# A change to a kernel

A Trainium2 kernel in raw Bass. Each change is traced through the code before it is run; then its result is given, and at the end why.

## The inputs

From the reference program:

~~~python
kernel_name = 'mk_flamingo_gated_d1_seqx_r4_3ae2ac'
~~~

The reference program's inputs, by name, type and shape:

~~~text
x: float32 [8, 512, 256]
ctx_1024: float32 [8, 512, 256]
g_xattn: float32 [1]
g_ffn: float32 [1]
L0_xattn_Wq: float32 [256, 256]
L0_xattn_bq: float32 [256]
L0_xattn_Wk: float32 [256, 256]
L0_xattn_bk: float32 [256]
L0_xattn_Wv: float32 [256, 256]
L0_xattn_bv: float32 [256]
L0_xattn_Wo: float32 [256, 256]
L0_xattn_bo: float32 [256]
L0_ffn_clip_x: float32 [1]
L0_ffn_clip_down: float32 [1]
L0_ffn_w_gate: float32 [704, 256]
L0_ffn_w_up: float32 [704, 256]
L0_ffn_w_down: float32 [256, 704]
~~~

## The kernel

This version passes the check below. Parts that the changes do not touch are left out, as marked.

~~~python
from contextlib import ExitStack
import concourse.bass as bass
from concourse import mybir
F32 = mybir.dt.float32
BF16 = mybir.dt.bfloat16
ALU = mybir.AluOpType
ACT = mybir.ActivationFunctionType
AX = mybir.AxisListType
RMAX = bass.bass_isa.ReduceOp.max
P = 128
B, S, D, H = 8, 512, 256, 16
DK = D // H
NC = S // P
DC = D // P
CT = B * P
BANK = 512
I = 704
IC = (I + P - 1) // P
IL = I - (IC - 1) * P
EPS = 1e-5
QMAX = 127.0
MAGIC = 12582912.0
LOWEST = -3.0e38
K_PARTS = (0, 0, 1, 1, 2, 2, 0, 1)
Q_PARTS = (0, 1, 0, 1, 0, 1, 2, 2)
K_WRITTEN = (0, 1, 2, 3, 4)
Q_WRITTEN = (0, 1, 2, 3, 6)
WRITES = len(K_WRITTEN)
K_COPIED = ((5, 4, 1), (6, 0, 1), (7, 2, 1))
Q_COPIED = ((4, 0, 2), (7, 6, 1))
def row_copies(is_q, c):
    return [(is_q, c, *rows) for rows in (K_COPIED, Q_COPIED)[is_q]]
EARLY_COPIES = row_copies(0, 0) + row_copies(1, 0) + row_copies(0, 1) + row_copies(0, 2)
LATE_COPIES = row_copies(0, 3) + row_copies(1, 1) + row_copies(1, 2) + row_copies(1, 3)
LATE_EVERY = 8
def copy_rows(sp, k_stack, q_stack, what, k_copied, q_copied):
    is_q, c, dst, src, n = what
    stack, done = (q_stack, q_copied[c]) if is_q else (k_stack, k_copied[c])
    sp.dma_start(stack[c, :, dst * DK:(dst + n) * DK, :].rearrange("h d x -> h (d x)"),
                 stack[c, :, src * DK:(src + n) * DK, :].rearrange("h d x -> h (d x)")).then_inc(done, 16)
def bcast_rows(vec, n):
    return vec.rearrange("(a n) -> a n", a=1).to_broadcast([P, n])
def add_identity(pool, tile, value, done):
    pool.memset(tile, 0.0).then_inc(done, 1)
    pool.wait_ge(done, 1)
    pool.affine_select(out=tile, in_=tile, compare_op=ALU.not_equal, fill=value, base=0,
                       pattern=[[-1, P]], channel_multiplier=1).then_inc(done, 1)
class Chain:
    def __init__(self, eng, sem):
        self.eng, self.sem, self.n = eng, sem, 0
    def __call__(self, ins):
        self.n += 1
        ins.then_inc(self.sem, 1)
        self.eng.wait_ge(self.sem, self.n)
KRING = 4
NT = NC * B
# ... lines 57 to 68 stand in the diff
    x_v = x.rearrange("b (c p) d -> c p b d", p=P)
    c_v = ctx_in.rearrange("b (c p) d -> c p b d", p=P)
    UB, PSLOTS = 3, 4
    with ExitStack() as es:
        def sb(name, shape, dt=F32):
            return es.enter_context(nc.sbuf_tensor(name, shape, dt))
        ident = sb("ident", [P, P])
# ... lines 76 to 78 left out
        xT = sb("xT", [P, 2, DC, CT])
        cT = sb("cT", [P, 2, DC, CT])
# ... lines 81 to 85 left out
        parts = sb("parts", [P, GB, 3, CT], BF16)
# ... lines 87 to 98 left out
        tmp = sb("tmp", [P, B])
        w_max = sb("w_max", [P, 2 * IC + DC])
        w_inv = sb("w_inv", [P, 2 * IC + DC])
        psT = es.enter_context(nc.psum_tensor("psT", [P, 2, BANK], F32))
        psP = es.enter_context(nc.psum_tensor("psP", [P, PSLOTS, BANK], F32))
        psV = es.enter_context(nc.psum_tensor("psV", [P, 2, BANK], F32))
        s = {n: sem(n) for n in (
# ... lines 106 to 112 stand in the diff
        UN = 8
        GROUPS = 2 * DC
        START = ((4,), (5,), (6,), (7, 8), (9, 10), (11, 12), (13, 14), (15,))
        def group(c, g):
            return (g // DC, g % DC) if c == 0 else (g % 2, g // 2)
        def turns(c, i):
            if c == 0:
                return START[i]
            return ((c + 1) * TR + i,) if c + 1 < NC else ()
# ... lines 122 to 132 stand in the diff
            return B // 2 + i // 2 if c == 1 and i % 2 else None
        def written_before(u):
            for i in range(GB):
                yield i, 16 * WRITES * len(range(i, u, GB))
        with nc.Block() as block:
            @block.sync
            def _(sp):
# ... lines 140 to 147 left out
                for dst, src in ((bk_s, bk), (bq_s, bq)):
                    for dc in range(DC):
                        sp.dma_start(dst[:, dc:dc + 1], src[dc * P:(dc + 1) * P].rearrange("(h d o) -> d h o", d=DK, o=1),
# ... lines 151 to 155 left out
                for i, w in enumerate((wg, wu)):
# ... lines 157 to 160 left out
                for c in range(NC):
# ... lines 162 to 165 left out
                    for g in range(GROUPS):
                        m, dc = group(c, g)
                        u = c * GROUPS + g
                        sp.wait_ge(s["part2_ready"], 2 * (u + 1))
                        sp.wait_ge(s["part3_ready"], 2 * (u + 1))
                        stack, plan, written = ((k_stack, K_PARTS, K_WRITTEN), (q_stack, Q_PARTS, Q_WRITTEN))[m]
                        h0 = dc * (H // DC)
                        for r in written:
                            sp.dma_start(stack[c, h0:h0 + H // DC, r * DK:(r + 1) * DK, :].rearrange("h d x -> d h x"),
                                         parts[:, u % GB, plan[r], :]).then_inc(stacked[u % GB], 16)
# ... lines 176 to 182 stand in the diff
            def _(pool):
# ... lines 184 to 190 stand in the diff
                    col = slice(n * BANK, (n + 1) * BANK)
# ... lines 192 to 197 stand in the diff
            def _(pe):
                def turn(k):
                    c, w = k // TR, k % TR
                    if w < TR // 2:
                        src = cb
                        if w == 0:
                            pe.wait_ge(c_loaded[c % 2], 16 * (c // 2 + 1))
                    else:
                        src = xb
# ... lines 207 to 215 left out
                    for j in range(4):
                        last = nc.tensor.transpose(psT[:, k % 2, j * P:(j + 1) * P],
                                                   src[:, c % 2, bg * 4 + j, dc * P:(dc + 1) * P], ident[:])
                    last.then_inc(s["transposed"], 1)
                def project(c, i):
                    (m, dc), n = group(c, i // 2), i % 2
                    u = c * UN + i
                    w_p, copied = ((wk_p, "c_copied"), (wq_p, "x_copied"))[m]
                    aT = (cT, xT)[m][:, c % 2]
                    if n == 0:
                        if c == 0:
                            pe.wait_ge(s["w_permuted"], m + 1)
                        pe.wait_ge(s[copied], (c + 1) * TR // 2)
                    if u >= PSLOTS:
                        pe.wait_ge(s["rest_ready"], u - PSLOTS + 1)
                    for kc in range(DC):
                        last = nc.tensor.matmul(psP[:, u % PSLOTS, :], w_p[:, kc, dc * P:(dc + 1) * P],
                                                aT[:, kc, n * BANK:(n + 1) * BANK],
                                                start=kc == 0, stop=kc == DC - 1)
                    last.then_inc(s["projected"], 1)
                def project_v(v):
# ... lines 237 to 241 left out
                    for j in range(2):
                        b = 2 * b2 + j
                        for kc in range(DC):
                            last = nc.tensor.matmul(psV[:, v % 2, j * D:(j + 1) * D],
                                                    cT[:, c % 2, kc, b * P:(b + 1) * P], wv_s[:, kc, :],
                                                    start=kc == 0, stop=kc == DC - 1)
# ... lines 248 to 254 stand in the diff
                    else:
                        pe.wait_ge(s["x_copied"], NC * TR // 2)
                    rows = P if t % IC < IC - 1 else IL
                    for dc in range(DC):
                        if t < 2 * IC:
                            last = nc.tensor.transpose(psT[:, t % 2, :].bitcast(BF16)[:, dc * P:dc * P + rows],
                                                       wrq[0:rows, t, dc * P:(dc + 1) * P], ident_b[0:rows, 0:rows])
                        else:
                            i = (t - 2 * IC) * P
                            last = nc.tensor.transpose(psT[0:rows, t % 2, :].bitcast(BF16)[:, dc * P:(dc + 1) * P],
                                                       drq[:, dc, i:i + rows], ident_b[:])
                    last.then_inc(s["w_turned"], 1)
# ... lines 267 to 269 left out
                for c in range(NC):
                    for i in range(UN):
# ... lines 272 to 276 left out
                        if v_turn(c, i) is not None:
# ... lines 278 to 280 left out
                pe.wait_ge(s["diag_set"], 1)
                pe.wait_ge(s["ones_set"], 1)
                pe.wait_ge(s["w_stored"], 3 * IC)
                for dc in range(DC):
                    last = nc.tensor.matmul(psT[:, 0, dc * P:(dc + 1) * P], ones[:], diag[:, dc, :], start=True, stop=True)
                last.then_inc(s["wd_row_ready"], 1)
            @block.scalar
            def _(act):
# ... lines 289 to 291 left out
                def copy_ctx(k):
                    c, w = k // TR, k % TR
                    if c >= 2 and w == 0:
                        act.wait_ge(s["projected"], (c - 1) * UN)
                        act.wait_ge(s["v_projected"], (c - 1) * B // 2)
                    act.wait_ge(s["transposed"], k + 1)
                    nc.scalar.activation(cT[:, c % 2, w // 2, (w % 2) * BANK:(w % 2 + 1) * BANK],
                                         psT[:, k % 2, :], ACT.Copy).then_inc(s["c_copied"], 1)
                def store_weights(t):
                    act.wait_ge(s["w_turned"], t + 1)
                    rows = P if t % IC < IC - 1 else IL
                    if t < 2 * IC:
                        nc.scalar.activation(
                            wT[:, t // IC, :, (t % IC) * P:(t % IC) * P + rows],
                            psT[:, t % 2, :].bitcast(BF16)[:, 0:2 * P].rearrange("p (c n) -> p c n", n=P)[:, :, 0:rows],
                            ACT.Copy).then_inc(s["w_stored"], 1)
                    else:
                        nc.scalar.activation(wd_T[0:rows, t - 2 * IC, :], psT[0:rows, t % 2, :].bitcast(BF16)[:, 0:D],
                                             ACT.Copy).then_inc(s["w_stored"], 1)
                def second_part(u):
                    g, n = u // 2, u % 2
                    act.wait_ge(s["rest_ready"], u + 1)
                    nc.scalar.activation(parts[:, g % GB, 1, n * BANK:(n + 1) * BANK], rest[:, u % UB, :],
                                         ACT.Copy).then_inc(s["part2_ready"], 1)
                act.wait_ge(s["ones_set"], 1)
                nc.scalar.activation(warm[:], ones[:, 0:B], ACT.Sqrt).then_inc(s["warmed"], 1)
                for w_p, w_s, loaded in ((wk_p, wk_s, "wk_loaded"), (wq_p, wq_s, "wq_loaded")):
                    act.wait_ge(s[loaded], 16)
                    nc.scalar.activation(w_p[:].rearrange("p c (e d h) -> p (c e) d h", e=DC, d=DK),
                                         w_s[:].rearrange("p c (e h d) -> p (c e) d h", e=DC, d=DK),
                                         ACT.Copy).then_inc(s["w_permuted"], 1)
# ... lines 323 to 348 left out
                act.wait_ge(s["wd_row_ready"], 1)
                nc.scalar.activation(wd_row[:], psT[:, 0, 0:D], ACT.Copy).then_inc(s["w_stored"], 1)
            @block.vector
            def _(dve):
# ... lines 353 to 363 left out
                def normalise(c):
# ... lines 365 to 371 left out
                    for b in range(B):
                        last = nc.vector.tensor_scalar(xc[:, b, :], xc[:, b, :], mv[:, b, 0:1], rstd[:, b:b + 1],
                                                       ALU.subtract, ALU.mult)
                    last.then_inc(s["xn_ready"], 1)
                def copy_x(k):
                    c, w = k // TR, k % TR - TR // 2
                    if c >= 2 and w == 0:
                        dve.wait_ge(s["projected"], (c - 1) * UN)
# ... lines 380 to 393 left out
                def weight_steps():
                    wstep = Chain(dve, s["w_chain"])
# ... lines 396 to 402 left out
                    for src, _, at, rows, n in regions:
                        last = nc.vector.tensor_reduce(w_max[0:rows, at:at + n], src, AX.X, ALU.max,
                                                       apply_absolute_value=True)
                        yield
                    wstep(last)
                    wstep(nc.vector.tensor_scalar(w_scale[:], w_max[:], 1.0 / QMAX, None, ALU.mult))
                    wstep(nc.vector.reciprocal(w_inv[:], w_scale[:]))
                    for src, _, at, rows, n in regions:
# ... lines 411 to 422 stand in the diff
                                                       w_scale[:, 2 * IC + dc:2 * IC + dc + 1], None, ALU.mult)
                    last.then_inc(s["diag_set"], 1)
                pieces = weight_steps()
                variance(0)
                normalise(0)
                dve.wait_ge(s["b_loaded"], 16 * 2 * DC)
                for c in range(NC):
                    for i in range(UN):
                        (m, dc), n = group(c, i // 2), i % 2
                        u = c * UN + i
                        g = u // 2
                        dve.wait_ge(s["part1_ready"], u + 1)
                        if u >= UB:
                            dve.wait_ge(s["part3_ready"], u - UB + 1)
                        nc.vector.scalar_tensor_tensor(
                            out=rest[:, u % UB, :], in0=psP[:, u % PSLOTS, :], scalar=(bk_s, bq_s)[m][:, dc:dc + 1],
                            in1=parts[:, g % GB, 0, n * BANK:(n + 1) * BANK], op0=ALU.add, op1=ALU.subtract
# ... lines 440 to 443 left out
                        if v_turn(c, i) is not None:
# ... lines 445 to 449 left out
                        for _ in range(weight_pieces(c, i)):
                            next(pieces, None)
                for _ in pieces:
                    pass
                for v in range(B, NC * B // 2):
                    store_v(v)
def maxima(nc, sem, k_stack, q_stack, keep):
    shift, stacked = keep["shift"], keep["stacked"]
    LANES = 2
    GROUPS = B // LANES
# ... lines 460 to 539 stand in the diff
        rows = slice(32 * (b % (B // 2)), 32 * (b % (B // 2) + 1))
        sp.dma_start(rows_out[:, :, b, :].rearrange("a (r p) q -> p (a r) q", p=32),
                     out_s[rows, :].rearrange("p (r b q) -> p r b q", b=2, q=P)[:, :, b // (B // 2), :]).then_inc(stored, 16)
def attend(nc, sem, k_stack, q_stack, out_parts, ffn_small, x_first, keep):
    vpad, shift, ks, qs, out_s = keep["vpad"], keep["shift"], keep["ks"], keep["qs"], keep["out_s"]
    k_loaded, q_loaded, stored = keep["k_loaded"], keep["q_loaded"], keep["stored"]
    HB = B // 2
    STEPS = NC * H
# ... lines 548 to 550 left out
    RING = 22
    PAIRS = H // 2
    QP = P // 2
    SCORES = 3
    def pool_share(i, ending):
        i %= STEPS
        if ending and i >= STEPS - H:
# ... lines 558 to 561 left out
    def shift_at(qc, kc):
        return keep["shift"][:, kc, bass.ds(qc * P, P)].rearrange("p (a q) -> p a q", a=1)
    with ExitStack() as es:
        def sb(name, shape, dt=F32):
            return es.enter_context(nc.sbuf_tensor(name, shape, dt))
        e = sb("e", [P, RING // 2, QP, 2, B, 2])
# ... lines 568 to 570 left out
        minus, zero_w = keep["minus"], keep["zero_w"]
        ps = [es.enter_context(nc.psum_tensor(f"ps_att{i}", [P, BANK], F32)) for i in range(SCORES)]
        recip_v = es.enter_context(nc.psum_tensor("recip_v", [P, BANK], F32))
        acc = es.enter_context(nc.psum_tensor("acc", [P, 4 * BANK], F32))
        (scored, exped, sum_done, recip_ready, recip_copied, pool_scaled, dve_scaled, multiplied,
         gathered, shift_set) = (sem(n) for n in ("scored", "exped", "sum_done", "recip_ready",
                                       "recip_copied", "pool_scaled", "dve_scaled", "multiplied", "gathered", "shift_set"))
        def e_at(g, b0, b1):
            slot = g % RING
# ... lines 580 to 582 left out
        with nc.Block() as block:
            @block.sync
            def _(sp):
                def chunk(qc, first, last):
                    for i in range(STEPS):
# ... lines 588 to 591 left out
                        sp.wait_ge(scored, qc * (2 * STEPS) + (2 * i + 2))
# ... lines 593 to 597 left out
                        if first and nxt and nxt % H == 0:
                            sp.wait_ge(keep["k_copied"][nxt // H], 16 * len(K_COPIED))
                        if not last and i == STEPS - H:
                            sp.wait_ge(keep["q_copied"][qc + 1], 16 * len(Q_COPIED))
# ... lines 602 to 620 left out
                sp.wait_ge(scored, 2 * ALL)
# ... lines 622 to 627 left out
            def _(pe):
                def scores(qc, i, half):
                    kc, h = i // H, i % H
# ... lines 631 to 638 left out
                    if preset(n):
                        pe.wait_ge(shift_set, n // 4 + 1)
# ... lines 641 to 648 left out
                    last.then_inc(scored, 1)
                def times_v(g, half):
                    kc, h = g % STEPS // H, g % H
# ... lines 652 to 685 left out
            @block.scalar
            def _(act):
                def gather(done):
                    act.wait_ge(multiplied, done)
                    nc.scalar.activation(out_s[:], acc[:], ACT.Copy).then_inc(gathered, 1)
                def chunk(qc, first):
                    for i in range(STEPS):
                        if not (first and i < RING):
                            act.wait_ge(multiplied, qc * STEPS + (i - RING + 1))
                        for half in range(2):
                            act.wait_ge(scored, qc * (2 * STEPS) + (2 * i + half + 1))
                            nc.scalar.activation(
                                e_at(qc * STEPS + i, half * HB, (half + 1) * HB).rearrange("p q b i -> p b q i"),
                                ps[(qc * (2 * STEPS) + 2 * i + half) % SCORES][:].rearrange("p (b q i) -> p b q i", b=HB, i=2),
                                ACT.Exp,
                                scale=DK ** -0.5).then_inc(exped, 1)
                            n = qc * (2 * STEPS) + 2 * i + half
                            if preset(n + SCORES):
# ... lines 704 to 710 stand in the diff
                            gather(qc * STEPS)
                chunk(0, True)
                for qc in range(1, NC):
                    chunk(qc, False)
                act.wait_ge(stored, (NC - 1) * 16 * B)
                gather(ALL)
            @block.gpsimd
            def _(pool):
                def chunk(qc, ending):
                    for i in range(STEPS):
                        kc = i // H
                        if i % H == 0:
                            pool.wait_ge(recip_ready, qc * NC + (kc + 1))
                        share = pool_share(i, ending)
                        part = e_at(qc * STEPS + i, 0, share)
                        nc.gpsimd.tensor_tensor(part, part, by_pairs(recip[:, kc % 2, :], share), ALU.mult
                                                ).then_inc(pool_scaled, 1)
                for qc in range(NC - 1):
                    chunk(qc, False)
                chunk(NC - 1, True)
            @block.vector
            def _(dve):
                def scale(g, ending=False):
                    kc = g % STEPS // H
                    share = pool_share(g, ending)
                    part = e_at(g, share, B)
                    nc.vector.tensor_tensor(part, part, by_pairs(recip_v[:, (kc % 2) * P:(kc % 2 + 1) * P], B - share),
                                            ALU.mult).then_inc(dve_scaled, 1)
                SUMS = PAIRS + 1
                def chunk(qc):
                    for i in range(STEPS):
                        kc, h = i // H, i % H
                        g = qc * STEPS + i
                        region = g // H
                        if g >= SLAG:
                            if h == SLAG % H:
                                dve.wait_ge(recip_copied, (g - SLAG) // H + 1)
                            scale(g - SLAG)
# ... lines 749 to 756 left out
                        if h == H - 1:
# ... lines 758 to 762 left out
                            if region >= 2:
                                dve.wait_ge(pool_scaled, (region - 1) * H)
                            nc.vector.reciprocal(recip[:, kc % 2, :], summed[:]).then_inc(recip_ready, 1)
# ... lines 766 to 774 left out
def ffn(nc, sem, x, out_parts, out, keep):
# ... lines 776 to 781 left out
    with ExitStack() as es:
        def sb(name, shape, dt=F32):
            return es.enter_context(nc.sbuf_tensor(name, shape, dt))
# ... lines 785 to 797 left out
        s = {n: sem("f_" + n) for n in (
# ... lines 799 to 803 left out
        written = sem("f_written")
        with ExitStack() as e1:
            def sb1(name, shape, dt=F32):
                return e1.enter_context(nc.sbuf_tensor(name, shape, dt))
# ... lines 808 to 817 left out
            with nc.Block() as block:
                @block.sync
                def _(sp):
                    for c in range(NC):
                        if c:
                            sp.dma_start(x2[:, c * B:(c + 1) * B, :], x_v[c]).then_inc(x_loaded[c], 16)
                        else:
                            store_sums(sp, out_parts[NC - 1:NC], keep["out_s"], keep["stored"])
                        if c == 1:
                            sp.wait_ge(keep["stored"], 16 * B * NC)
                            sp.dma_start(oT[:, NC - 1], out_parts[NC - 1].rearrange("(m p) b q -> p m (b q)", p=P)
                                         ).then_inc(keep["o_loaded"][NC - 1], 16)
                @block.gpsimd
                def _(pool):
                    pool.wait_ge(s["bias_ready"], 1)
                    for c in range(NC):
                        pool.wait_ge(x_loaded[c], 16)
                        for half in range(2):
                            t = slice(c * B + half * TB, c * B + (half + 1) * TB)
                            src = x2[:, t, :] if c else keep["x_first"][:, t, :]
                            nc.gpsimd.tensor_tensor(x2[:, t, :], src, bo_g[:].rearrange("p (a n) -> p a n", a=1)
                                                    .to_broadcast([P, TB, D]), ALU.add).then_inc(s["x_biased"], 1)
                    pool.wait_ge(s["x_biased"], 2 * NC)
                    add_identity(pool, ident_b[:], 1.0, s["id_b"])
                    pool.wait_ge(s["xmax_ready"], 1)
                    nc.gpsimd.partition_all_reduce(amax[:, 1:2], amax[:, 0:1], P, RMAX).then_inc(s["xmax_all"], 1)
                @block.tensor
                def _(pe):
                    pe.wait_ge(keep["small_loaded"], 16 * 6)
                    for n in range(NT // 2):
                        c, b2 = n // PAIRS, n % PAIRS
                        if b2 == 0:
                            pe.wait_ge(keep["o_loaded"][c], 16)
                        if n >= 8:
                            pe.wait_ge(s["x2_ready"], n - 7)
                        for j in range(2):
                            b = 2 * b2 + j
                            for m in range(DC):
                                last = nc.tensor.matmul(psY[:, n % 8, j * D:(j + 1) * D], oT[:, c, m, b * P:(b + 1) * P],
                                                        wo_s[:, m, :], start=m == 0, stop=m == DC - 1)
                        last.then_inc(s["y_ready"], 1)
                @block.scalar
                def _(act):
                    act.wait_ge(keep["small_loaded"], 16 * 6)
                    nc.scalar.activation(tanh_g[:], gates[:, 0:2], ACT.Tanh).then_inc(s["tanh_ready"], 1)
                    nc.scalar.activation(minus_exp[:], gates[:, 2:4], ACT.Exp, scale=-1.0).then_inc(s["exp_ready"], 1)
                    act.wait_ge(s["tanh_ready"], 1)
                    def root_of(c):
                        act.wait_ge(s["var_ready"], c + 1)
                        t = slice(c * B, (c + 1) * B)
                        nc.scalar.activation(root[:, t], ve[:, t], ACT.Sqrt).then_inc(s["root_ready"], 1)
                    for c in range(NC):
                        act.wait_ge(s["var_ready"], c + 1)
                        t = slice(c * B, (c + 1) * B)
                        nc.scalar.activation(root[:, t], ve[:, t], ACT.Sqrt).then_inc(s["root_ready"], 1)
                        act.wait_ge(s["shift_ready"], c + 1)
                        for k in range(c * B, (c + 1) * B if c < NC - 1 else c * B + TB):
                            ins = nc.scalar.activation(xn[:, k, :], x2[:, k, :], ACT.Identity, scale=rstd[:, k:k + 1],
                                                       bias=nbias[:, k:k + 1])
                            if k % TB == TB - 1:
                                ins.then_inc(s["xn_ready"], 1)
                    nc.scalar.activation(spare[:], tanh_g[:, 0:1], ACT.Silu)
                @block.vector
                def _(dve):
# ... lines 882 to 950 left out
        with ExitStack() as e2:
# ... lines 952 to 974 left out
            with nc.Block() as block:
                @block.scalar
                def _(act):
                    def rounds(n):
                        blk = xn[:, n * TB:(n + 1) * TB, :]
                        nc.scalar.activation(blk, blk, ACT.Copy, scale=x_scale[:, 2:3], bias=MAGIC).then_inc(s["rounded"], 1)
                    def turned(n):
# ... lines 982 to 984 left out
                        nc.scalar.activation(xqT[:, n % 2], psX[:, n % 2, :].rearrange("p (m t) -> p m t", m=DC),
                                             ACT.Copy).then_inc(s["xqT_ready"], 1)
# ... lines 987 to 989 left out
                    for n in range(NB):
                        for j in range(IC):
                            k = n * IC + j
                            rows = rows_of(j)
# ... lines 994 to 996 left out
                            nc.scalar.activation(sil[0:rows, k % SB, :], psG[0:rows, k % GB, :], ACT.Silu,
                                                 scale=gscale[0:rows, j:j + 1]).then_inc(s["sil_ready"], 1)
                            if j in POOL_J:
# ... lines 1000 to 1002 left out
                                nc.scalar.activation(up[0:rows, m % 2, :], psU[0:rows, k % UB, :], ACT.Copy,
                                                     scale=gscale[0:rows, IC + j:IC + j + 1]).then_inc(s["u_ready"], 1)
# ... lines 1005 to 1009 left out
                def _(dve):
# ... lines 1011 to 1027 left out
                    for n in range(NB):
                        for j in range(IC):
                            k = n * IC + j
                            rows = rows_of(j)
# ... lines 1032 to 1051 left out
                def _(pool):
                    pool.memset(hs[IL:P, :, IC - 1, :], 0.0).then_inc(s["pad_set"], 1)
                    pool.wait_ge(s["pad_set"], 1)
                    for n in range(NB):
                        for j in POOL_J:
                            k = n * IC + j
                            m = counts(k)[1]
                            rows = rows_of(j)
                            pool.wait_ge(s["u_ready"], m + 1)
                            nc.gpsimd.tensor_tensor(hs[0:rows, n, j, :], up[0:rows, m % 2, :], sil[0:rows, k % SB, :],
                                                    ALU.mult).then_inc(s["h_pool"], 1)
                    pool.wait_ge(s["hmax_ready"], 1)
                    nc.gpsimd.partition_all_reduce(amax[:, 3:4], amax[:, 2:3], P, RMAX).then_inc(s["hmax_all"], 1)
                @block.tensor
                def _(pe):
                    def turn(n):
                        pe.wait_ge(s["xq_ready"], n + 1)
                        if n >= 2:
                            pe.wait_ge(s["xqT_ready"], n - 1)
                        for m in range(DC):
                            for t in range(TB):
                                last = nc.tensor.transpose(psX[:, n % 2, m * BANK + t * P:m * BANK + (t + 1) * P],
                                                           xq[:, n % 2, t, m * P:(m + 1) * P], ident_b[:])
                        last.then_inc(s["xq_turned"], 1)
                    turn(0)
                    for n in range(NB):
                        pe.wait_ge(s["xqT_ready"], n + 1)
                        for j in range(IC):
                            if j == 1 and n + 1 < NB:
                                turn(n + 1)
                            rows = rows_of(j)
                            k = n * IC + j
                            if k >= GB:
                                pe.wait_ge(s["sil_ready"], k - GB + 1)
                            for i, dst, slot in ((0, psG, k % GB), (1, psU, k % UB)):
                                if i == 1 and k >= UB:
                                    wait_up(pe, k - UB)
                                for m in range(DC):
                                    last = nc.tensor.matmul(dst[0:rows, slot, :], wT[:, i, m, j * P:j * P + rows],
                                                            xqT[:, n % 2, m, :], start=m == 0, stop=m == DC - 1)
                            last.then_inc(s["gu_ready"], 1)
        with ExitStack() as e3:
# ... lines 1094 to 1096 left out
            with nc.Block() as block:
                @block.scalar
                def _(act):
                    def rounds(n):
                        nc.scalar.activation(hs[:, n], hs[:, n], ACT.Copy, scale=h_scale[:, 2:3], bias=MAGIC
                                             ).then_inc(s["h_rounded"], 1)
                    for n in range(NB):
                        rounds(n)
                        act.wait_ge(s["h_rounded"], n + 1)
                        if n >= 2:
                            act.wait_ge(s["down_ready"], n - 1)
                        nc.scalar.activation(hq[:, n % 2, DVE_H:IC], hs[:, n, DVE_H:IC], ACT.Copy, bias=-MAGIC
                                             ).then_inc(s["hq_act"], 1)
                @block.vector
                def _(dve):
                    HALF = TB // 2
# ... lines 1113 to 1144 left out
                def _(pe):
                    for n in range(NB):
                        pe.wait_ge(s["hq_ready"], n + 1)
                        if n >= 4:
                            pe.wait_ge(s["down_used"], 2 * (n - 3))
                        for t in range(TB):
                            for j in range(IC):
                                rows = P if j < IC - 1 else IL
                                last = nc.tensor.matmul(psD[:, n % 4, t * D:(t + 1) * D], hq[0:rows, n % 2, j, t * P:(t + 1) * P],
                                                        wd_T[0:rows, j, :], start=j == 0, stop=j == IC - 1)
                        last.then_inc(s["down_ready"], 1)
                @block.sync
                def _(sp):
                    for n in range(NB):
                        for half in range(2):
                            sp.wait_ge(s["sum_ready"], 2 * n + half + 1)
                            c, b0 = n * TB // B, n * TB % B + 2 * half
                            t = n * TB + 2 * half
                            sp.dma_start(o_v[c, :, b0:b0 + 2, :], xn[:, t:t + 2, :]).then_inc(written, 16)
                    sp.wait_ge(written, 16 * 2 * NB)
def flamingo_block(nc, x, ctx_in, g_x, g_f, wq, bq, wk, bk, wv, bv, wo, bo, clip_x, clip_d, wg, wu, wd, out):
    k_stack = nc.dram_tensor("k_stack", [NC, H, P, CT], BF16, kind="Internal").ap()
    q_stack = nc.dram_tensor("q_stack", [NC, H, P, CT], BF16, kind="Internal").ap()
    out_parts = nc.dram_tensor("out_parts", [NC, D, B, P], F32, kind="Internal").ap()
    with ExitStack() as ctx:
        def sem(name):
            return ctx.enter_context(nc.semaphore(name))
        def sb(name, shape, dt):
            return ctx.enter_context(nc.sbuf_tensor(name, shape, dt))
# ... lines 1174 to 1176 left out
        at, piece = 0, {}
# ... lines 1178 to 1182 left out
        keep = {
# ... lines 1184 to 1201 left out
            "k_loaded": [sem(f"k_loaded{i}") for i in range(KRING)],
            "q_loaded": [sem(f"q_loaded{h}") for h in range(H)],
            "o_loaded": [sem(f"o_loaded{c}") for c in range(NC)],
            "small_loaded": sem("small_loaded"),
            "x_first": piece["ks"].rearrange("p (b d) -> p b d", d=D),
            "x_loaded": [sem(f"x_again{c}") for c in range(NC)],
            "stored": sem("stored"),
        }
        with ExitStack() as att:
            keep["shift"] = att.enter_context(nc.sbuf_tensor("shift", [P, NC, S], BF16))
            keep["minus"] = att.enter_context(nc.sbuf_tensor("minus", [P, P], BF16))
            keep["zero_w"] = att.enter_context(nc.sbuf_tensor("zero_w", [P, P], BF16))
            keep["stacked"] = [sem(f"stacked{i}") for i in range(GB)]
            keep["first_loaded"] = sem("first_loaded")
            keep["k_copied"] = [sem(f"k_copied{c}") for c in range(NC)]
            keep["q_copied"] = [sem(f"q_copied{c}") for c in range(NC)]
            prepare(nc, sem, x, ctx_in, wq, bq, wk, bk, wv, bv, wg, wu, wd, k_stack, q_stack, keep)
            maxima(nc, sem, k_stack, q_stack, keep)
            attend(nc, sem, k_stack, q_stack, out_parts, (wo, bo, g_x, g_f, clip_x, clip_d),
                   x[:, 0:P, :].rearrange("b p d -> p b d"), keep)
        ffn(nc, sem, x, out_parts, out, keep)
# ... lines 1223 to 1240 left out
~~~

## The check

Each version is built for the chip and then run in the instruction-level simulator with its race detector on. The run must end, and the outputs must be finite and agree with the reference within bounds. A version can fail by a data race, a semaphore race, a deadlock, NaN or inf, wrong values, a read of memory that it has not written, or a refusal by the build. The simulator fills memory that was never written with NaN and refuses most reads of bytes that still belong to an earlier tile.

## Change 1, to the kernel above

~~~diff
--- before.py
+++ after.py
@@ -57,12 +57,16 @@
 TB = 4
 GB = 3
 HALF = P // 2
-HEAD_LOADED = 16 * 4
-def load_head(sp, h, k_stack, q_stack, k_dst, q_dst, loaded):
-    for j in range(2):
-        for dst, stack in ((k_dst, k_stack), (q_dst, q_stack)):
-            sp.dma_start(dst[j * HALF:(j + 1) * HALF], stack[:, h, 0:HALF, :].rearrange("c p x -> p c x")
-                         ).then_inc(loaded, 16)
+def load_pair(sp, p, k_stack, q_stack, even, odd, both, loaded):
+    def rows(stack, h):
+        return stack[:, h, 0:HALF, :].rearrange("c p x -> p c x")
+    if even is not None:
+        sp.dma_start(even[0:HALF], rows(k_stack, 2 * p)).then_inc(loaded, 16)
+    if both is not None:
+        for j in range(2):
+            sp.dma_start(both[j * HALF:(j + 1) * HALF], rows(q_stack, 2 * p + j)).then_inc(loaded, 16)
+    if odd is not None:
+        sp.dma_start(odd[HALF:P], rows(k_stack, 2 * p + 1)).then_inc(loaded, 16)
 def prepare(nc, sem, x, ctx_in, wq, bq, wk, bk, wv, bv, wg, wu, wd, k_stack, q_stack, keep):
     wT, wd_T, w_scale, wd_row = keep["wT"], keep["wd_T"], keep["w_scale"], keep["wd_row"]
     stacked, vpad, xb, cb, drow, drq = (keep[n] for n in ("stacked", "vpad", "xb", "cb", "drow", "drq"))
@@ -106,7 +110,7 @@
             "wk_loaded", "wq_loaded", "b_loaded", "v_w_loaded", "ffn_w_loaded", "v_projected", "v_stored", "id_f", "id_b", "ones_set", "var_ready", "root_ready",
             "xn_ready", "transposed", "c_copied", "x_copied", "projected", "part1_ready", "rest_ready",
             "part2_ready", "part3_ready", "chain", "w_quantised", "w_turned",
-            "w_stored", "diag_set", "wd_row_ready", "w_chain", "w_permuted", "minus_set", "zeros_set", "v_zeroed", "warmed")}
+            "w_stored", "diag_set", "wd_row_ready", "w_chain", "w_permuted", "minus_set", "zeros_set", "v_zeroed", "k_zeroed", "warmed")}
         x_loaded = [sem(f"x_loaded{i}") for i in range(2)]
         c_loaded = [sem(f"c_loaded{i}") for i in range(2)]
         TR = 2 * DC * 2
@@ -122,11 +126,11 @@
         def weight_turns(c, i):
             if c + 1 < NC:
                 return ()
-            return range(5 * (i - 4), min(5 * (i - 3), 3 * IC)) if i >= 4 else ()
+            return range(2 * i, 2 * i + 2 if i < UN - 1 else 3 * IC)
         def weight_pieces(c, i):
-            if c + 1 < NC:
-                return 1 if c + 2 == NC and i in (1, 3, 5, 6, 7) else 0
-            return 2 if i < 3 else 1
+            if c == 1:
+                return 1 if i not in (0, 2) else 0
+            return (1 if i not in (0, 2) else 0) + (i >= 4) if c == 2 else 0
         def v_turn(c, i):
             if c == 0 and i < B // 2:
                 return i
@@ -176,7 +180,7 @@
                 for i, count in written_before(NC * GROUPS - 2):
                     sp.wait_ge(stacked[i], count)
                 sp.wait_ge(s["w_turned"], 3 * IC)
-                load_head(sp, 0, k_stack, q_stack, keep["k_first"], keep["q_first"], keep["first_loaded"])
+                load_pair(sp, 0, k_stack, q_stack, keep["k_first"], None, keep["q_first"], keep["first_loaded"])
                 for i in range(GB):
                     sp.wait_ge(stacked[i], 16 * WRITES * len(range(i, NC * 2 * DC, GB)))
             @block.gpsimd
@@ -184,7 +188,7 @@
                 pool.memset(ones[:], 1.0).then_inc(s["ones_set"], 1)
                 add_identity(pool, ident[:], 1.0, s["id_f"])
                 add_identity(pool, ident_b[:], 1.0, s["id_b"])
-                add_identity(pool, keep["minus"][:], -0.5, s["minus_set"])
+                add_identity(pool, keep["minus"][:], -1.0, s["minus_set"])
                 pool.memset(keep["zero_w"][:], 0.0).then_inc(s["zeros_set"], 1)
                 for u in range(NC * UN):
                     g, n = u // 2, u % 2
@@ -192,6 +196,10 @@
                     pool.wait_ge(s["part2_ready"], u + 1)
                     nc.gpsimd.tensor_tensor(parts[:, g % GB, 2, col], rest[:, u % UB, :], parts[:, g % GB, 1, col],
                                             ALU.subtract).then_inc(s["part3_ready"], 1)
+                pool.wait_ge(s["w_turned"], 3 * IC)
+                pool.wait_ge(s["part3_ready"], NC * UN)
+                pool.memset(keep["k_first"][HALF:P], 0.0).then_inc(s["k_zeroed"], 1)
+                pool.wait_ge(s["k_zeroed"], 1)
                 pool.memset(vpad.rearrange("p c b (r e d) -> p (c b r) e d", e=3, d=DK)[:, :, 1, :], 0.0
                             ).then_inc(s["v_zeroed"], 1)
             @block.tensor
@@ -248,7 +256,7 @@
                     last.then_inc(s["v_projected"], 1)
                 def turn_weights(t):
                     if t == 0:
-                        pe.wait_ge(s["w_quantised"], 1)
+                        pe.wait_ge(s["w_quantised"], 5)
                         pe.wait_ge(s["id_b"], 2)
                     if t >= 2:
                         pe.wait_ge(s["w_stored"], t - 1)
@@ -411,12 +419,14 @@
                         for j in range(n):
                             last = nc.vector.tensor_scalar(src[:, j, :], src[:, j, :], w_inv[0:rows, at + j:at + j + 1],
                                                            MAGIC, ALU.mult, ALU.add)
+                            if j == 2:
+                                yield
                         yield
                     wstep(last)
                     for src, dst, at, rows, n in regions:
-                        last = nc.vector.tensor_scalar(dst, src, MAGIC, None, ALU.subtract)
-                    last.then_inc(s["w_quantised"], 1)
-                    yield
+                        nc.vector.tensor_scalar(dst, src, MAGIC, None, ALU.subtract).then_inc(s["w_quantised"], 1)
+                        if rows == P:
+                            yield
                     dve.wait_ge(s["id_f"], 2)
                     for dc in range(DC):
                         last = nc.vector.tensor_scalar(diag[:, dc, :], ident[:],
@@ -460,80 +470,97 @@
     UNITS = GROUPS * NC
     RING = 2
     COPIED = NC - 1
+    COUPLES = H // 2
     with ExitStack() as es:
-        k_head = es.enter_context(nc.sbuf_tensor("k_head", [P, 2, NC, CT], BF16))
-        q_head = es.enter_context(nc.sbuf_tensor("q_head", [P, 2, NC, CT], BF16))
+        def head_tile(name):
+            return es.enter_context(nc.sbuf_tensor(name, [P, NC, CT], BF16))
+        k_even = [keep["k_first"], head_tile("k_even1")]
+        k_odd = [head_tile("k_odd0"), head_tile("k_odd1")]
+        q_both = [keep["q_first"], head_tile("q_both1")]
         copies = es.enter_context(nc.sbuf_tensor("copies", [P, RING, COPIED, LANES * S], BF16))
         high = es.enter_context(nc.sbuf_tensor("high", [P, NC, LANES * S], BF16))
         ps = es.enter_context(nc.psum_tensor("ps_max", [P, NC, LANES * S], F32))
-        loaded = [sem(f"head_loaded{i}") for i in range(2)]
-        scored, copied, updated, high_set, folded = (
-            sem(n) for n in ("max_scored", "max_copied", "max_updated", "high_set", "max_folded"))
-        def k_of(h):
-            return k_head[:, h % 2] if h else keep["k_first"]
-        def q_of(h):
-            return q_head[:, h % 2] if h else keep["q_first"]
+        even_loaded, odd_loaded = ([sem(f"{n}{i}") for i in range(2)] for n in ("even_loaded", "odd_loaded"))
+        scored, copied, direct, updated, tiles_zeroed, folded = (
+            sem(n) for n in ("max_scored", "max_copied", "max_direct", "max_updated", "tiles_zeroed", "max_folded"))
         with nc.Block() as block:
             @block.sync
             def _(sp):
-                for h in range(1, H):
-                    if h >= 3:
-                        sp.wait_ge(scored, (h - 1) * UNITS)
-                    load_head(sp, h, k_stack, q_stack, k_of(h), q_of(h), loaded[h % 2])
-                    if 2 <= h < 2 + len(EARLY_COPIES):
-                        copy_rows(sp, k_stack, q_stack, EARLY_COPIES[h - 2], keep["k_copied"], keep["q_copied"])
+                early = list(EARLY_COPIES)
+                for p in range(COUPLES):
+                    if p >= 2:
+                        sp.wait_ge(scored, 2 * (p - 1) * UNITS)
+                    if p:
+                        load_pair(sp, p, k_stack, q_stack, k_even[p % 2], None, q_both[p % 2], even_loaded[p % 2])
+                    load_pair(sp, p, k_stack, q_stack, None, k_odd[p % 2], None, odd_loaded[p % 2])
+                    if p >= 2:
+                        for what in early[2 * (p - 2):2 * (p - 1)]:
+                            copy_rows(sp, k_stack, q_stack, what, keep["k_copied"], keep["q_copied"])
+                sp.wait_ge(keep["k_copied"][0], 16 * len(K_COPIED))
+                sp.wait_ge(keep["q_copied"][0], 16 * len(Q_COPIED))
+                sp.wait_ge(scored, (H - 2) * UNITS)
                 for h in range(H):
                     if h < KRING:
-                        if h == 0:
-                            sp.wait_ge(keep["k_copied"][0], 16 * len(K_COPIED))
                         sp.dma_start(keep["ks"][:, h, :], k_stack[0, h]).then_inc(keep["k_loaded"][h], 16)
-                    if h == 0:
-                        sp.wait_ge(keep["q_copied"][0], 16 * len(Q_COPIED))
                     sp.dma_start(keep["qs"][:, h, :], q_stack[0, h]).then_inc(keep["q_loaded"][h], 16)
             @block.tensor
             def _(pe):
                 for g in range(H * GROUPS):
                     h, bp = g // GROUPS, g % GROUPS
-                    if h == 0:
-                        if bp == 0:
-                            pe.wait_ge(keep["first_loaded"], HEAD_LOADED)
+                    p = h // 2
+                    if bp == 0 and h == 0:
+                        pe.wait_ge(keep["first_loaded"], 16 * 3)
+                    elif bp == 0 and h % 2 == 0:
+                        pe.wait_ge(even_loaded[p % 2], 16 * 3 * ((p + 1) // 2))
                     elif bp == 0:
-                        pe.wait_ge(loaded[h % 2], (h + 1) // 2 * HEAD_LOADED if h % 2 else h // 2 * HEAD_LOADED)
+                        pe.wait_ge(odd_loaded[p % 2], 16 * (p // 2 + 1))
+                    if bp == 0 and 1 <= h <= 3:
+                        pe.wait_ge(tiles_zeroed, h)
+                    k_head = (k_even, k_odd)[h % 2][p % 2]
                     for kc in range(NC):
                         if g and kc == COPIED:
-                            pe.wait_ge(updated, g * 2 - 1)
+                            pe.wait_ge(direct, g)
                         elif g:
                             pe.wait_ge(copied, g * COPIED + (kc + 1 - COPIED))
                         for j in range(LANES):
                             b = bp * LANES + j
                             last = nc.tensor.matmul(
-                                ps[:, kc, j * S:(j + 1) * S], k_of(h)[:, kc, b * P:(b + 1) * P],
-                                q_of(h).rearrange("p c (b q) -> p c b q", q=P)[:, :, b, :], start=True, stop=True)
+                                ps[:, kc, j * S:(j + 1) * S], k_head[:, kc, b * P:(b + 1) * P],
+                                q_both[p % 2].rearrange("p c (b q) -> p c b q", q=P)[:, :, b, :], start=True, stop=True)
                         last.then_inc(scored, 1)
+            @block.gpsimd
+            def _(pool):
+                zeros = (k_odd[0], slice(0, HALF)), (k_even[1], slice(HALF, P)), (k_odd[1], slice(0, HALF))
+                for n, (tile, rows) in enumerate(zeros):
+                    if n:
+                        pool.wait_ge(tiles_zeroed, n)
+                    pool.memset(tile[rows], 0.0).then_inc(tiles_zeroed, 1)
             @block.scalar
             def _(act):
                 for g in range(H * GROUPS):
-                    if g >= RING:
-                        act.wait_ge(updated, 2 * (g - RING) + 2)
+                    if g > RING:
+                        act.wait_ge(updated, g - RING)
                     for kc in range(COPIED):
                         act.wait_ge(scored, g * NC + (kc + 1))
-                        nc.scalar.activation(copies[:, g % RING, kc, :], ps[:, kc, :], ACT.Copy).then_inc(copied, 1)
+                        dst = copies[:, g % RING, kc, :] if g else high[:, kc, :]
+                        nc.scalar.activation(dst, ps[:, kc, :], ACT.Copy).then_inc(copied, 1)
             @block.vector
             def _(dve):
-                nc.vector.memset(high[:], LOWEST).then_inc(high_set, 1)
-                dve.wait_ge(high_set, 1)
                 for g in range(H * GROUPS):
-                    if g:
-                        dve.wait_ge(updated, 2 * g - 1)
                     dve.wait_ge(scored, g * NC + NC)
+                    if g == 0:
+                        nc.vector.tensor_copy(high[:, COPIED, :], ps[:, COPIED, :]).then_inc(direct, 1)
+                        continue
+                    dve.wait_ge(direct, g)
                     nc.vector.tensor_tensor(high[:, COPIED, :], ps[:, COPIED, :], high[:, COPIED, :], ALU.max
-                                            ).then_inc(updated, 1)
-                    if g:
-                        dve.wait_ge(updated, 2 * g)
+                                            ).then_inc(direct, 1)
                     dve.wait_ge(copied, (g + 1) * COPIED)
+                    if g > 1:
+                        dve.wait_ge(updated, g - 1)
                     nc.vector.tensor_tensor(high[:, 0:COPIED, :], copies[:, g % RING], high[:, 0:COPIED, :], ALU.max
                                             ).then_inc(updated, 1)
-                dve.wait_ge(updated, 2 * GROUPS * H)
+                dve.wait_ge(updated, GROUPS * H - 1)
+                dve.wait_ge(direct, GROUPS * H)
                 nc.vector.tensor_tensor(shift[:], high[:, :, 0:S], high[:, :, S:2 * S], ALU.max).then_inc(folded, 1)
 def store_sums(sp, rows_out, out_s, stored, some=range(B)):
     for b in some:
@@ -704,7 +731,7 @@
                                 act.wait_ge(exped, n + 1)
                                 nc.scalar.activation(ps[n % SCORES][:].rearrange("p (b q) -> p b q", q=P),
                                                      shift_at(qc, (i + 1) // H).to_broadcast([P, HB, P]), ACT.Copy,
-                                                     scale=-0.5).then_inc(shift_set, 1)
+                                                     scale=-1.0).then_inc(shift_set, 1)
                         if i == LAG - 1 and not first:
                             if qc >= 2:
                                 act.wait_ge(stored, 16 * B * (qc - 1))
~~~

### Trace

1. Hunks in order.
- `load_head` becomes `load_pair`: K of an even head goes to partitions 0–63, K of the odd head to 64–127, and both Q heads share one tile.
- Semaphore `k_zeroed` is added.
- `weight_turns` and `weight_pieces` are rescheduled.
- The prepare sync queue loads pair 0 into `k_first`/`q_first`.
- `minus` becomes -1.0.
- Pool zeroes `k_first[HALF:P]` late in prepare.
- The `w_quantised` wait goes from 1 to 5, and `weight_steps` gets new yields.
- `maxima` gets new tiles, new semaphores, a Pool block and first-write handling of `high`.
- The `attend` scale goes from -0.5 to -1.0.

2. Scale. Before, `load_head` put the same 64 rows in both halves for K and Q, so the contraction over 128 rows gave twice the score, and -0.5 undid that. Now a K tile has 64 live rows and 64 zero rows, so the product is the plain score and -1.0 fits. `minus` and the activation `scale` both change. Rows 0:HALF hold 4 parts (K_PARTS 0,0,1,1 with Q_PARTS 0,1,0,1), the same as before.

3. `load_pair` counts. The prepare call has even=`k_first`, odd=None and both=`q_first`, so it issues 1+2 = 3 DMAs. This matches `first_loaded` at 16*3. For p=1.., the even call issues 3 DMAs on `even_loaded[p%2]`.
- The wait is `16*3*((p+1)//2)`. For p=1 it is 48, and p=3 gives 96 on semaphore 1.
- For p=2, (3)//2=1 gives 48 on semaphore 0, since p=0 used `first_loaded`. For p=4, 5//2=2 is right.
- The odd wait is `16*(p//2+1)`: p=0 and p=1 give 16, p=2 gives 32.
- Could DMAs of pairs p and p+2 both fill one semaphore? Pair p+2 is issued after `scored >= 2*(p+1)*UNITS`, so PE has already passed pair p's waits.

4. Shape of `even[0:HALF]`. `maxima` uses `k_even[p % 2]`, either `keep["k_first"]` or a tensor handle [P, NC, CT]. The source is "c p x -> p c x", [64,4,1024]. The definition of `k_first` lies in left-out lines (1174–1201). The old code used `keep["k_first"]` as k_dst with `k_dst[j*HALF:(j+1)*HALF]` and `k_of(h)[:, kc, b*P:...]`, so it is [P,NC,CT]. `q_of(h).rearrange` was called on `keep["q_first"]`, which is therefore an AP. Now `q_both[p % 2].rearrange(...)` is also called on the raw handle from `head_tile("q_both1")` at p=1. Does a handle have `rearrange`?
- Elsewhere handles take `[:]` first: `bo_g[:].rearrange`, `w_p[:].rearrange`, `psT[:, ...]`.
- Counter-examples on printed lines are `vpad.rearrange(...)`, which comes from `keep` and may be an AP piece, and `keep["x_first"]`, made from `piece["ks"].rearrange`, likewise possibly an AP.
- `out_s[rows, :]` and `recip[:, ...]` are indexed first, and `keep["shift"][:, kc, ...]` as well.

No printed line calls `rearrange` directly on a plain `sbuf_tensor`. Whether the handle offers the method is builder behaviour, so it is noted as a risk and not decided.

5. `k_first` and its zeroing. Pool waits for `w_turned >= 3*IC`, and the sync load waits for the same count before loading `k_first`, so `k_first` aliases storage read by the transposes (`wrq`, or `drq`). Last reader: the transposes read `wrq`/`drq`. DVE writes of those end at `w_quantised`, which PE awaits at 5. The Pool memset covers partitions 64–127 and the DMA writes 0–63, so they are disjoint. The added `part3_ready >= NC*UN` wait is met by Pool itself. Does Pool's wait deadlock? `w_turned` needs PE's last turns at c=3, i=7, independent of Pool's later work; Pool's loop ends first. `vpad` zeroing comes after `k_zeroed`, and the first use of `vpad`'s zeros lies in attend. Does `store_v`, partly in unseen lines, wait on `v_zeroed`? If `store_v` waited before its final writes, Pool would already be past the loop, or would need `w_turned`. PE's `project_v` at v>=2 waits on `v_stored`, so a wait inside early `store_v` calls would have stalled already: the old memset also followed the full part3 loop. The middle stripe (index 1 of e=3) is separate from stored data, so no early wait is needed. Only the final `for v in range(B, ...)` could wait; `w_turned` does not need it.

6. `weight_pieces` against PE. IC = 6, 3*IC = 18. Turns at c=3: i=0 gives 0,1; i=6 gives 12,13; i=7 gives range(14,18). All 18 are covered. PE at c=3, i=0 needs `w_quantised >= 5`. Pieces available: c=1 gives 6 (i=1,3,4,5,6,7). c=2 gives 1 at i=1,3 and 2 at i=4..7, so 10. The total is 16 before c=3, where there are none; `for _ in pieces` finishes after the loop.

7. Yields needed. `regions` is partly hidden (396–402). The `w_quantised` wait of 5 implies five regions: wg, wu and wd, with gate/up each split into full (IC-1=5 columns) and last (IL=64 rows, n=1), plus drow with n=DC=2. That is 5 regions, of which 2 have rows 64 and 3 have rows P. Reduce yields 5. The scale loop yields 5 plus one for each region with n>=3 (two), giving 7. The subtract loop yields 3 if `rows == P`. The sum is 15 yields. With 16 `next` calls, call 16 runs the tail after the last yield.

8. Is every subtract done by call 16? Calls 1..12 end on the reduce and scale yields. Call 13 runs `wstep(last)` and subtracts up to the first P region, and calls 14 and 15 run up to the second and third. A trailing 64-row region, if there were one, would fall in call 16. The tail then waits `id_f` and sets `diag`. An unseen yield in 396–402 could move the tail, in which case `for _ in pieces` would run after c=3, while the c=3 DVE steps wait on PE projections that PE issues after `turn_weights(0)`. The old total helps: old pieces were c=2 5, c=3 2*3+5=11, 16 also, against 5+5+1=11 yields, with old turns at i>=4. The printed lines give 15 against 16, which is consistent. The chain covers the last `tensor_scalar` only; `wstep(last)` waits for it and DVE completes in order, as FIFO.

9. The `j == 2` yield interleaves other DVE work between columns of one region; each column is separate, so no dependency breaks. `w_chain` counts are unaffected. `w_quantised` now counts 5, from DVE only.

10. ACT `store_weights` and the PSUM `psT` share. `turn_weights(0)` now runs at c=3, i=0 instead of i=4. PE's `psT` slots: turns of x for c=3 (k up to 31) must be copied, guarded by `x_copied >= NC*TR//2` in the else branch of line 249 and, presumably, `c_copied` in the hidden part; the printed else branch belongs to `t>=2`. For t=0/1, `psT[:, t%2]` last held x turns 30 and 31, copied by DVE; the wait requires 32//2=16 x copies per... NC*TR/2 = 4*8/2=16 of x, and c=3's turns end at c=2 since `turns(c,i)` gives (c+1)*TR+i. DVE copies those in c=2. The ACT order in hidden lines 323–348 uses `weight_turns` presumably; not printed.

11. `maxima` PE, g=0: it waits on `first_loaded` only. `k_first` zeros were finished in prepare before the Block end. h=1 waits `tiles_zeroed>=1` (`k_odd0`), h=2 needs 2 (`k_even1`, p=1), h=3 needs 3 (`k_odd1`). The Pool order matches. h=4 onwards reuses the tiles, with DMA writing only the live half.

12. PSUM reuse. GROUPS=4, and bank kc is 1024 fp32 columns, wait LANES*S=1024, so two banks per kc, 8 banks in all. PE at g: kc<3 waits `copied >= 3g+kc-2`, i.e. 3(g-1)+kc+1. kc=3 waits `direct >= g`. `direct` is incremented once per g, so it reaches g after g-1's read.

13. ACT: g=0 writes `high[0:3]`; g>=1 writes `copies[g%2]`. g=1 and g=2 are free; g=3 waits `updated >= 1`, which is g=1's update of slot 1. g=4 needs 2. DVE: g=1 waits `copied >= 6`, which covers `high` from g=0. g>1 waits `updated >= g-1`. The final waits are `updated >= 31*2+1 = 63` and `direct >= 64`, and both counts match the loop (H*GROUPS=64).

14. SP: for p>=2 it waits `scored >= 2*(p-1)*16`, so pair p-2 is finished: 2 heads × 16 units × (p-1) pairs. Early copies: K_COPIED 3 + Q_COPIED 2 + 3 + 3 = 11; slices p=2..7 give 12 places. `k_copied[0]` has 3 and `q_copied[0]` 2, issued at p=2 and p=3 (and one at p=4). The copies write rows at or beyond part 4 (64 up), while the maxima read 0:64, so there is no overlap.

15. `scored >= (H-2)*UNITS` before loading `ks`/`qs`. `x_first` is a view of `piece["ks"]`, and `k_first` probably lies over `ks` too. Last use of `k_first`/`q_first` is pair 6 (p%2==0), heads 12 and 13, finished at scored = 14*16 = (H-2)*UNITS. This closes the alias exactly. The Pool zeros in `k_first[64:128]` are read only up to then too.

16. Space: before 2 tiles ×2 ×8192 B = 32 KiB; now 4 tiles × 8 KiB = 32 KiB. Equal.

17. Weighing. Step 12's counts and step 15's alias guard close, as do the semaphores. The riskiest new access is PE's read of zero halves, closed by `pe.wait_ge(tiles_zeroed, h)`. Residual doubts are the raw-handle `rearrange` and the hidden weight regions. The forecast is that the version passes.

Verdict before the run: it passes the check (chance of passing: 77 in 100).

### Result

The version passed the check.

## Why change 1 passed

A near version failed with a data race:

~~~text
RaceCondition: Serialization hazard (Pool instruction with Q7 core 4 writing SBUF partitions 64-79 then Pool instruction with Q7 core 0 writing SBUF partitions 64-79): the earlier instruction is Pool instruction #45 and engine Pool is only synchronized with Pool instructions through #42 when the current instruction issues; two Q7 cores both reading, or both writing, the same 16 SBUF partitions at the same time can corrupt data and hang the Pool engine (seen on trn2 hardware). Make the Pool engine wait for the earlier instruction's completion before it issues the current one.
Earlier instruction:
[cut]
~~~

From that version to this one:

~~~diff
--- before.py
+++ after.py
@@ -198,5 +198,7 @@
                                             ALU.subtract).then_inc(s["part3_ready"], 1)
                 pool.wait_ge(s["w_turned"], 3 * IC)
+                pool.wait_ge(s["part3_ready"], NC * UN)
                 pool.memset(keep["k_first"][HALF:P], 0.0).then_inc(s["k_zeroed"], 1)
+                pool.wait_ge(s["k_zeroed"], 1)
                 pool.memset(vpad.rearrange("p c b (r e d) -> p (c b r) e d", e=3, d=DK)[:, :, 1, :], 0.0
                             ).then_inc(s["v_zeroed"], 1)
@@ -529,5 +531,8 @@
             @block.gpsimd
             def _(pool):
-                for tile, rows in ((k_odd[0], slice(0, HALF)), (k_even[1], slice(HALF, P)), (k_odd[1], slice(0, HALF))):
+                zeros = (k_odd[0], slice(0, HALF)), (k_even[1], slice(HALF, P)), (k_odd[1], slice(0, HALF))
+                for n, (tile, rows) in enumerate(zeros):
+                    if n:
+                        pool.wait_ge(tiles_zeroed, n)
                     pool.memset(tile[rows], 0.0).then_inc(tiles_zeroed, 1)
             @block.scalar
~~~

The easiest place to break was Pool's `pool.memset(keep["k_first"][HALF:P], 0.0)`. It starts at partition 64, and a Pool instruction's cores count from its operand's start, so core 0 writes 64-79. The `tensor_tensor` calls before it span all 128 partitions, where core 4 writes 64-79. The Trainium skill's GPSIMD reference says consecutive Pool instructions are no barrier between cores; the message adds the rule that decides, that two cores may not both write the same 16 partitions unsynchronised.

`pool.wait_ge(s["part3_ready"], NC * UN)` makes Pool see all 32 of its own subtractions finished first. `pool.wait_ge(s["k_zeroed"], 1)` covers the mirror case, since the `vpad` memset that follows is likely full-height.

The near version lacked both. Its message has core 4 first, then core 0, so the pair is likely a late `tensor_tensor` and the `k_first` memset; the waits it did have reached only #42, not #45. The second wait alone is not run. The `tiles_zeroed` waits in `maxima` separate neighbouring memsets on disjoint halves, and the first and third, both on partitions 0-63, use the same cores there, so this message does not show them needed.

The old kernel had no half-height memset there: its `vpad` memset followed the loop directly. The counts of `copied`, `direct`, `updated` and the load semaphores also hold.

On a chip. No chip run of this version is shown, and a pass in the simulator leaves that open.

The trace in hindsight. The forecast was right. The count checks in steps 3, 12, 13 and 14 recount correctly, and step 15's `(H - 2) * UNITS` is exactly the end of head 13. But step 5 saw the added `part3_ready` wait only as "met by Pool itself" and never asked why it was needed; step 11 checked just the Pool order, and step 17 named another risk. The Q7 core hazard was missed. The pass settles step 4's doubt that a raw handle accepts `rearrange`, for the builder. Steps 5 (the `project_v` and `v_stored` waits), 7, 8, 10 and 15 (the piece layout) rested on left-out lines or guesses.

To carry over. When a change adds a Pool instruction on a partition slice that does not start at 0, map its Q7 cores from that start, compare them with the neighbouring Pool instructions' cores on the same partitions, and look for a Pool wait on the earlier one's completion.
